# A change to a kernel

A Trainium2 kernel in raw Bass for eight cores. Each change is traced through the code before it is run; then its result is given, and at the end why.

## The inputs

From the reference program:

~~~python
kernel_name = 'mk_recurrent_d1_jaxref_r8_6a5a20'
~~~

The reference program's inputs, by name, type and shape, before any split over the cores:

~~~text
L0_attn_hidden_states: float32 [4, 1024, 256]
L0_attn_Wq: float32 [256, 2048]
L0_attn_bq: float32 [2048]
L0_attn_Wcmp: float32 [256, 1]
L0_attn_bcmp: float32 [1]
L0_attn_Wk: float32 [256, 128]
L0_attn_bk: float32 [128]
L0_attn_Wv: float32 [256, 128]
L0_attn_bv: float32 [128]
L0_attn_Wlk: float32 [256, 2048]
L0_attn_blk: float32 [2048]
L0_attn_Wlv: float32 [256, 2048]
L0_attn_blv: float32 [2048]
L0_attn_qn_w: float32 [128]
L0_attn_kn_w: float32 [128]
L0_attn_Wo: float32 [2048, 256]
L0_attn_bo: float32 [256]
L0_ffn_W1: float32 [1024, 256]
L0_ffn_W2: float32 [256, 1024]
L0_ffn_W3: float32 [1024, 256]
~~~

## The kernel

This version passes the check below. Parts that the changes do not touch are left out, as marked.

~~~python
from contextlib import ExitStack
import concourse.bass as bass
from concourse import mybir
F32, F16, BF16 = mybir.dt.float32, mybir.dt.float16, mybir.dt.bfloat16
ALU, ACT, AX = mybir.AluOpType, mybir.ActivationFunctionType, mybir.AxisListType
B, S, HID, NH, D, FF = 4, 1024, 256, 16, 128, 1024
CORES = 8
PARTS = CORES // B
P = 128
RATIO, TOPK = 4, 8
HALF = D // 4
ROT = 2 * HALF
KC = HID // P
NT = S // P
OWN = S // PARTS
QT = OWN // P
KVR = OWN + P
KT = KVR // P
KV0 = S - KVR
C = S // RATIO
CT = P // RATIO
CPAD = C - QT * CT
FC = FF // P
W = 512
TILES = NH * QT
K0, Q, K1, V0, V1 = range(5)
KSPLIT, VSPLIT = KVR // 2, 3 * P
PIECE = {K0: (1, 0, KSPLIT), Q: (0, P, OWN), K1: (1, KSPLIT, KVR - KSPLIT),
         V0: (2, 0, VSPLIT), V1: (2, VSPLIT, KVR - VSPLIT)}
# ... lines 30 to 36 stand in the diff
FWHT_SCALE = float(FF) ** -0.5
EXP = ACT.Exp
LOG_EXP = "natural_log_exp_and_others"
def layout(parts):
# ... lines 41 to 45 left out
SM, SM_COLS = layout((("wk", KC * D), ("wv", KC * D), ("bv", 2 * D), ("bo", HID), ("wcmp", HID), ("bias", NH * 4),
                      ("bk", 1), ("bk_turned", 1), ("bcmp", 1), ("qw", 1), ("kw", 1)))
CS, CS_COLS = layout((("ident", P), ("group", CT), ("had", P)))
BF, BF_COLS = layout((("ident", P), ("mask_l", 2 * 2 * P), ("mask_s", QT * C)))
TAB = KVR + C
# ... lines 51 to 57 left out
START, LAST = -1, TILES + LAG_PV + 1
# ... lines 59 to 63 left out
HW = OWN // HALVES
HT = HW // P
GROUP = ((0, 4), (4, 8), (8, 12), (12, 14), (14, 16))
def timetable():
    jobs = {m: [] for m in range(START - 1, LAST)}
# ... lines 69 to 72 left out
        jobs[m].sort(key=lambda j: (j[0] not in SUMMED, j[0] not in (V0, V1), j[1], j[0]))
    jobs[START - 1] = [(i, 0) for i in (K0, K1, Q, SK0, SK1, SQ)] + [(K0, 1), (Q, 1), (SK0, 1), (V0, 0)]
    for kind, steps in STEPS.items():
# ... lines 76 to 82 left out
BUTTERFLY_STEPS = (5, 8, 11, 14, 17, 19)
# ... lines 84 to 89 left out
def program(nc, x, xown, wqkv, wo, w1t, w3t, w2t, small, consts, spread, tables, masks, out):
    ctx = ExitStack()
    with ctx:
        def sb(name, shape, dt):
            return ctx.enter_context(nc.sbuf_tensor(name, shape, dt))
        def bank(name):
            return ctx.enter_context(nc.psum_tensor(name, [P, W], F32))
        def sem(name):
            return ctx.enter_context(nc.semaphore(name))
# ... lines 99 to 102 left out
        stg = [sb("stage0", [P, KC * FF], F32), sb("stage1", [P, KC * FF], F32)]
        xio = stg[0][:, 0:QT * HID].rearrange("p (t h) -> p t h", t=QT)
# ... lines 105 to 118 left out
        def ctx_of(u, cols):
            return by_heads[u // (NH // 2)][:, u % (NH // 2), cols]
        first, _ = layout((("x", NT * HID), ("cos", TAB), ("sin", TAB)))
# ... lines 122 to 124 left out
        xnh, xnl = sb("xnh", [P, KC, KVR], F16), sb("xnl", [P, KC, KVR], F16)
        WST = 3
        wst_ = sb("wst", [P, WST * 3 * KC * D], F32)
        wst = wst_[:, :].rearrange("p (u a k d) -> p u a k d", u=WST, a=3, k=KC)
        wch, wcl = sb("wch", [P, 2, 3, KC, D], F16), sb("wcl", [P, 2, 3, KC, D], F16)
        bvh = sb("bvh", [P, NH], F32)
# ... lines 131 to 137 stand in the diff
        sq = scratch[:, 3 * PROJ_COLS:4 * PROJ_COLS]
        rk = sb("rk", [P, 2, KSPLIT], F32)
        RB = 3
        rq, nrq = sb("rq", [P, RB, QT], F32), sb("nrq", [P, RB, QT], F32)
# ... lines 142 to 148 stand in the diff
        c_spread = scrap("spread", CT)
        c_lw = scrap("lw", CT).rearrange("p (r t) -> p r t", r=RATIO)
        c_gm, c_gs, c_gr = scrap("gm", CT), scrap("gs", CT), scrap("gr", CT)
        c_bd = scrap("bd").rearrange("p (t c) -> p t c", t=NT)
# ... lines 153 to 170 stand in the diff
        def cst(name, rows=slice(0, P)):
            a, b = CS[name]
            return cs[rows, a:b]
        ident = cst("ident")
        wk = par("wk").rearrange("p (k d) -> p k d", k=KC)
        wv = par("wv").rearrange("p (k d) -> p k d", k=KC)
        bias = par("bias")
        def head_bias(u, i, rows=slice(0, P)):
            return bias[rows, u * 4 + i:u * 4 + i + 1]
        J = [bank("proj0"), bank("proj1"), bank("proj2")]
# ... lines 181 to 186 stand in the diff
        x_in = [sem("x_in0"), sem("x_in1"), sem("x_in2")]
        w_in = [sem("w_in%d" % i) for i in range(WST)]
        w2_in, wo_in, xr_in, o_out = sem("w2_in"), sem("wo_in"), sem("xr_in"), sem("o_out")
        stage_in = [sem("stage_in%d" % i) for i in range(2)]
        set_done, cos_ready, tabk_ready, tabq_ready = (
            sem("set_done"), sem("cos_ready"), sem("tabk_ready"), sem("tabq_ready"))
        had_step, had_done = sem("had_step"), sem("had_done")
        stage_hi, stage_lo, bv_done = sem("stage_hi"), sem("stage_lo"), sem("bv_done")
        ln_stats, ln_aggr, ln_log, ln_rstd, xn_rows = (
            sem("ln_stats"), sem("ln_aggr"), sem("ln_log"), sem("ln_rstd"), sem("xn_rows"))
        xt_done, xth_done, xtl_done = sem("xt_done"), sem("xth_done"), sem("xtl_done")
        lg_done, lt_done, c_step, lw_sub, lw_exp, lw_done, wt_done, bd_done, ent_done, ent_copied = (
            sem("lg_done"), sem("lt_done"), sem("c_step"), sem("lw_sub"), sem("lw_exp"), sem("lw_done"),
            sem("wt_done"), sem("bd_done"), sem("ent_done"), sem("ent_copied"))
        ck_done, cv_done, ck_sq, ck_ss, ck_log, ck_rstd, ck_step, comp_done = (
            sem("ck_done"), sem("cv_done"), sem("ck_sq"), sem("ck_ss"), sem("ck_log"), sem("ck_rstd"),
            sem("ck_step"), sem("comp_done"))
        wqk_hi, wqk_lo, wv_hi, wv_lo = sem("wqk_hi"), sem("wqk_lo"), sem("wv_hi"), sem("wv_lo")
        proj_done, proj_used, square_done, v_done = (
            sem("proj_done"), sem("proj_used"), sem("square_done"), sem("v_done"))
        k_log, q_log, krstd_done, q_rstd, qrstd_done = (
            sem("k_log"), sem("q_log"), sem("krstd_done"), sem("q_rstd"),
            sem("qrstd_done"))
        sum_done, k_norm, lo_done = sem("sum_done"), sem("k_norm"), sem("lo_done")
        hi_done = {K0: sem("k0_hi_done"), Q: sem("q_hi_done"), K1: sem("k1_hi_done")}
# ... lines 212 to 224 stand in the diff
            return CPAD + CT * (t + 1)
        def split_tile(m):
            return divmod(m, QT)
        def low_place(u, i):
            return u * ROPED + ((K0, Q, K1) if u else (K0, K1, Q)).index(i)
        def k_place(u, i):
            return u * 2 + (K0, K1).index(i)
        ROWS = ((KV0 // P, KV0 // P + 4), (KV0 // P + 4, NT), (0, KV0 // P))
        GROUPS = ((3, 4, 5, 6), (7,), (0, 1, 2))
        STAGED = ((w1t, w1h, w1l, 0), (w3t, w3h, w3l, 1))
        SCH = KC * FF // W
        PREP = {m: n * SCH + i for n, steps in enumerate(PREP_STEPS) for i, m in enumerate(steps)}
        def staged_parts(n):
            _, h, l, buf = STAGED[n // SCH]
            cols = slice(n % SCH * W, (n % SCH + 1) * W)
            flat = "p a b -> p (a b)"
            return h[:, :, :].rearrange(flat)[:, cols], l[:, :, :].rearrange(flat)[:, cols], \
                stg[buf][:, n % SCH * W:(n % SCH + 1) * W]
        CONTEXT_AFTER = {u * QT + QT - 1: u for u in range(NH - 1)} | {(NH - 1) * QT + t: NH - 1 + t for t in range(QT)}
# ... lines 244 to 249 stand in the diff
        block = ctx.enter_context(nc.Block())
        @block.sync
        def _(sp):
            def load_rows(n):
                a, b = ROWS[n]
                sp.dma_start(xrow[:, a:b, :],
                             x[a * P:b * P, :].rearrange("(t p) h -> p t h", p=P)).then_inc(x_in[n], 16)
            def load_head(u):
                if u >= WST:
                    sp.wait_ge(wqk_lo, u - WST + 1)
                    sp.wait_ge(wv_lo, u - WST + 1)
                sp.dma_start(wst[:, u % WST, :, :, :].rearrange("p a k d -> p (a k d)"),
                             wqkv[u * P:u * P + P, :]).then_inc(w_in[u % WST], 16)
            def load_staged(n):
                src, _, _, buf = STAGED[n]
                sp.dma_start(stg[buf][:, :], src).then_inc(stage_in[n], 16)
            load_rows(0)
            sp.dma_start(cs[:, :], consts).then_inc(consts_in, 16)
            load_rows(1)
            load_rows(2)
            load_head(0)
            sp.dma_start(sml[:, :], small).then_inc(small_in, 16)
            sp.dma_start(cos_in[0:ROT, :], tables[0:ROT, :]).then_inc(tables_in, 16)
            sp.dma_start(sin_in[:, :], tables[ROT:2 * ROT, :]).then_inc(tables_in, 16)
            load_staged(0)
            load_head(1)
            sp.dma_start(c_spread, spread).then_inc(spread_in, 16)
# ... lines 277 to 291 stand in the diff
            sp.wait_ge(o_out, 16 * QT)
        @block.gpsimd
        def _(pool):
            def weights_low(u, v):
                pool.wait_ge(wv_hi if v else wqk_hi, u + 1)
                which = slice(2, 3) if v else slice(0, 2)
                flat = "p a k d -> p (a k d)"
                pool.tensor_tensor(wcl[:, u % 2, which, :, :].rearrange(flat),
                                   wst[:, u % WST, which, :, :].rearrange(flat),
                                   wch[:, u % 2, which, :, :].rearrange(flat),
                                   ALU.subtract).then_inc(wv_lo if v else wqk_lo, 1)
            def rope_sum(u, i):
                pool.wait_ge(proj_used, PIECES[i, u] + 1)
                pool.tensor_tensor(rot[0:ROT, u % 2, AT[i]], rot[0:ROT, u % 2, AT[i]], rot2[:, AT[i]],
                                   ALU.add).then_inc(sum_done, 1)
            def k_scale(u, i):
                pool.wait_ge(krstd_done, k_place(u, i) + 1)
                pool.wait_ge(sum_done, low_place(u, i) + 1)
                pool.tensor_tensor(rot[:, u % 2, AT[i]], rot[:, u % 2, AT[i]], rk[:, int(i == K1), :],
                                   ALU.mult).then_inc(k_norm, 1)
            def low(u, i):
                isk, a, n = PIECE[i]
                h, l = ((qh, ql), (kh, kl))[isk]
                cols = slice(a, a + n) if isk else slice(0, OWN)
# ... lines 316 to 327 stand in the diff
                pool.wait_ge(s_done, (len(GROUP) - 2) * QT + t + 1)
                pool.tensor_tensor(sums[:, t, :], sums[:, t, :], gate[:, t, :], ALU.mult).then_inc(z_done, 1)
                pool.wait_ge(z_done, t + 1)
                pool.tensor_tensor(xio[:, t, :], xio[:, t, :], sums[:, t, :], ALU.add).then_inc(base_done, 1)
            def staged_low(n):
                h, l, src = staged_parts(n)
                pool.wait_ge(stage_hi, n + 1)
                pool.tensor_tensor(l, src, h, ALU.subtract).then_inc(stage_lo, 1)
            def hadamard_stage(n, minus):
                src, dst = stg[n % 2], stg[1 - n % 2]
                r = (1 << n) * HID
                a = src[:, :].rearrange("p (g two r) -> p g two r", two=2, r=r)
                o = dst[:, :].rearrange("p (g two r) -> p g two r", two=2, r=r)
                if n:
                    pool.wait_ge(had_step, 2 * n)
                else:
                    pool.wait_ge(w2_in, 16)
                    pool.wait_ge(stage_lo, 2 * SCH)
                if minus:
                    pool.tensor_tensor(o[:, :, 1, :], a[:, :, 0, :], a[:, :, 1, :], ALU.subtract).then_inc(had_step, 1)
                else:
                    pool.tensor_tensor(o[:, :, 0, :], a[:, :, 0, :], a[:, :, 1, :], ALU.add).then_inc(had_step, 1)
# ... lines 350 to 359 left out
            pool.memset(eps_c[:, 0:1], LN_EPS)
            pool.memset(eps_c[:, 1:2], RMS_EPS)
            pool.memset(eps_c[:, 2:3], RMS_EPS * D).then_inc(set_done, 1)
            pool.memset(ones_f[:, :], 1.0).then_inc(set_done, 1)
# ... lines 364 to 370 stand in the diff
            pool.tensor_scalar(tabc[:, 0, :], cos_in[:, :], par("qw"), None, ALU.mult).then_inc(tabq_ready, 1)
            pool.tensor_scalar(tabs[0:ROT, :], sin_in[:, :], par("qw", slice(0, ROT)), None,
                               ALU.mult).then_inc(tabq_ready, 1)
            staged_low(0)
# ... lines 375 to 383 left out
            low(0, Q)
            weights_low(0, 1)
            rope_sum(1, K0)
            for n in range(2, SCH):
# ... lines 388 to 395 stand in the diff
                            do[task](u)
                if (n := PREP.get(m)) is not None:
                    staged_low(n)
                if m in BUTTERFLY_STEPS:
                    hadamard_stage(*divmod(BUTTERFLY_STEPS.index(m), 2))
                for kind, n in JOBS.get(m - 1, ()):
                    if kind == WOUT and n // QT == len(GROUP) - 2:
                        base(n % QT)
        @block.scalar
        def _(act):
            def weights_high(u, v):
                act.wait_ge(w_in[u % WST], 16 * (u // WST + 1))
                if u >= 2:
                    act.wait_ge(proj_done, PLACE[V1 if v else K1, u - 2] + 1)
                which = slice(2, 3) if v else slice(0, 2)
                flat = "p a k d -> p (a k d)"
                act.activation(wch[:, u % 2, which, :, :].rearrange(flat), wst[:, u % WST, which, :, :].rearrange(flat),
                               ACT.Copy).then_inc(wv_hi if v else wqk_hi, 1)
            def squares(u, i):
                act.wait_ge(proj_done, PLACE[i, u] + 1)
                isk, _, n = PIECE[i]
                act.activation(sq[:, AT[i]], bank_of(i, u)[:, 0:n], ACT.Square,
                               bias=head_bias(u, isk)).then_inc(square_done, 1)
# ... lines 419 to 426 stand in the diff
                act.wait_ge(proj_done, PLACE[kind, u] + 1)
                if n >= 2:
                    act.wait_ge(k_norm, n - 1)
                act.activation(to, bank_of(kind, u)[:, 0:KSPLIT], ACT.Ln, bias=eps_c[:, 1:2],
                               scale=1.0 / D).then_inc(k_log, 1)
                act.wait_ge(k_log, n + 1)
                act.activation(to, to, EXP, scale=-0.5).then_inc(krstd_done, 1)
            def q_factors(u):
                act.wait_ge(proj_done, PLACE[SQ, u] + 1)
                act.activation(nrq[:, u % RB, :], bank_of(SQ, u)[:, 0:QT], ACT.Ln,
                               bias=eps_c[:, 2:3]).then_inc(q_log, 1)
                act.wait_ge(q_log, u + 1)
                act.activation(rq[:, u % RB, :], nrq[:, u % RB, :], EXP, scale=-0.5).then_inc(q_rstd, 1)
            def q_negate(u):
                act.wait_ge(q_rstd, u + 1)
                act.activation(nrq[:, u % RB, :], rq[:, u % RB, :], ACT.Copy, scale=-1.0).then_inc(qrstd_done, 1)
            def exps(m):
# ... lines 444 to 459 stand in the diff
                act.activation(w2f[:, 2 * n:2 * n + 2, :].rearrange("p a b -> p (a b)"), bank_of(HAD, n)[:, :],
                               ACT.Copy).then_inc(had_done, 1)
            steps = [0]
            def logistic(to, of, scale, done):
                act.activation(to, of, EXP, scale=-scale).then_inc(logistic_step, 1)
                act.wait_ge(logistic_step, steps[0] + 1)
                act.activation(to, to, ACT.Ln, bias=ones_f[:, 0:1]).then_inc(logistic_step, 1)
                act.wait_ge(logistic_step, steps[0] + 2)
                act.activation(to, to, EXP, scale=-1.0).then_inc(done, 1)
                steps[0] += 2
            def hidden_gate(n):
# ... lines 471 to 474 left out
                logistic(f_th[:, n % 2, :], bank_of(FFU, n)[:, 0:HW], 1.0, th_done)
            def output_gate(t):
                place = PLACE[DOWN, t]
                act.wait_ge(proj_done, place + 1)
# ... lines 479 to 497 stand in the diff
                act.activation(h, src, ACT.Copy).then_inc(stage_hi, 1)
            def norm_factors(n):
                a, b = GROUPS[n][0], GROUPS[n][-1] + 1
                act.wait_ge(ln_aggr, sum(len(g) for g in GROUPS[:n + 1]))
                act.activation(lnr[:, a:b], lnm[:, a:b, 1], ACT.Ln, bias=eps_c[:, 0:1]).then_inc(ln_log, 1)
                act.wait_ge(ln_log, n + 1)
                act.activation(lnr[:, a:b], lnr[:, a:b], EXP, scale=-0.5).then_inc(ln_rstd, 1)
            def rows_high(n):
                g, k = divmod(n, KC)
                act.wait_ge(xt_done, n + 1)
                cols = slice(0, W) if g == 0 else slice(W, KVR)
                act.activation(xnh[:, k, cols], (SC, T)[g][k][:, 0:cols.stop - cols.start],
                               ACT.Copy).then_inc(xth_done, 1)
            def block_exp():
                act.wait_ge(lw_sub, 1)
                act.activation(c_lw[:, :, :], c_lw[:, :, :], EXP).then_inc(lw_exp, 1)
            def copy_entries():
                act.wait_ge(ent_done, 2)
                act.activation(c_ent[:, :, :].rearrange("p k c -> p (k c)"), T[1][:, :],
                               ACT.Copy).then_inc(ent_copied, 1)
# ... lines 518 to 538 left out
            act.activation(tabc[:, 1, :], cos_in[:, :], ACT.Copy, scale=par("kw")).then_inc(tabk_ready, 1)
            act.activation(tabs[ROT:2 * ROT, :], sin_in[:, :], ACT.Copy,
                           scale=par("kw", slice(0, ROT))).then_inc(tabk_ready, 1)
# ... lines 542 to 549 left out
            act.activation(bvh[:, :], bias[:, 2:NH * 4:4], ACT.Copy, scale=0.5).then_inc(bv_done, 1)
# ... lines 551 to 556 left out
            q_negate(0)
            squares(1, Q)
            compressed_norms()
            k_factors(1, K0)
# ... lines 561 to 568 stand in the diff
                    now = lambda task: m == step_of(task, u)
                    if now("weights qk high"):
                        weights_high(u, 0)
                    if now("factors K1"):
# ... lines 573 to 579 left out
                for kind, n in JOBS[m]:
                    if kind in (V0, V1):
                        v_rows(n, kind)
                    elif kind in (K0, Q, K1):
                        squares(n, kind)
                    elif kind not in (WOUT, *SUMMED):
                        {HAD: hadamard_rows, FFU: hidden_gate, DOWN: output_gate}[kind](n)
                if (n := CONTEXT_AFTER.get(m - LAG_PV)) is not None:
                    context(n)
                for u in range(NH):
                    if m == step_of("negated Q", u):
                        q_negate(u)
                if (n := PREP.get(m)) is not None:
                    staged_high(n)
# ... lines 594 to 601 stand in the diff
                isk, a, n = PIECE[i]
                if u == 0:
                    dve.wait_ge(tabk_ready if isk else tabq_ready, 2)
                dve.wait_ge(square_done, low_place(u, i) + 1)
# ... lines 606 to 609 left out
                bank_, pos = bank_of(i, u), slice(a, a + n)
                dve.scalar_tensor_tensor(rot[:, u % 2, AT[i]], bank_[:, 0:n], head_bias(u, isk), tabc[:, isk, pos],
                                         ALU.add, ALU.mult)
                for to, of in ((0, HALF), (HALF, 0)):
                    at = slice(isk * ROT + of, isk * ROT + of + HALF)
                    ins = dve.scalar_tensor_tensor(
                        rot2[to:to + HALF, AT[i]], bank_[of:of + HALF, 0:n], head_bias(u, 3 * isk, at),
                        tabs[at, pos], ALU.add, ALU.mult)
                ins.then_inc(proj_used, 1)
            def high(u, i):
                isk, a, n = PIECE[i]
                if isk:
                    dve.wait_ge(k_norm, k_place(u, i) + 1)
                else:
# ... lines 624 to 629 stand in the diff
                dve.wait_ge(scores_done, m + 1)
                if t == 0:
                    dve.wait_ge(qrstd_done, u + 1)
                by_itself(dve)
                dve.max(st[:, i, 0:TOPK], SC[i][:, 0:ns]).then_inc(top8_done, 1)
                dve.tensor_tensor_reduce(sloc[:, i, :], SC[i][:, C:W], mask_l[:, min(t, 1), :],
                                         1.0, -3.0e38, ALU.add, ALU.max, st[:, i, 8:9]).then_inc(locmax_done, 1)
            def mark(m):
                t, i = m % QT, m % 2
                ns = sparse_cols(t)
                dve.wait_ge(top8_done, m + 1)
                by_itself(dve)
                dve.match_replace(marked[:, i, 0:ns], st[:, i, 0:TOPK], SC[i][:, 0:ns], PICKED)
            def shift(m):
                (u, t), i = split_tile(m), m % 2
                dve.wait_ge(locmax_done, m + 1)
                dve.tensor_scalar(nm[:, i, :], st[:, i, 0:9:8], 0.1 * NEG, nrq[:, u % RB, t:t + 1], ALU.max,
                                  ALU.mult).then_inc(max_done, 1)
            def select(m):
# ... lines 649 to 655 stand in the diff
                dve.wait_ge(sum_sel, m + 1)
                dve.tensor_scalar(den[:, i, :], den[:, i, :], DEN_MIN, 2.0, ALU.max, ALU.mult).then_inc(den_done, 1)
            def factors(m):
                dve.wait_ge(den_done, m + 1)
                dve.reciprocal(rden[:, m % QT, :], den[:, m % 2, :]).then_inc(sel_done, 1)
# ... lines 661 to 668 left out
            def normalise_rows(n):
                dve.wait_ge(ln_rstd, n + 1)
                for t in GROUPS[n]:
                    dve.tensor_scalar(xrow[:, t, :], xrow[:, t, :], lnm[:, t, 0:1], lnr[:, t:t + 1], ALU.subtract,
                                      ALU.mult).then_inc(xn_rows, 1)
            def rows_low(n):
                g, k = divmod(n, KC)
                dve.wait_ge(xth_done, n + 1)
                cols = slice(0, W) if g == 0 else slice(W, KVR)
# ... lines 678 to 706 left out
            def block_diagonal():
                dve.wait_ge(wt_done, 1)
                dve.tensor_tensor(c_bd[:, :, :], X[:, WT].rearrange("p (t o) -> p t o", o=1).broadcast_to([P, NT, CT]),
                                  cst("group").rearrange("p (o c) -> p o c", o=1).broadcast_to([P, NT, CT]),
                                  ALU.mult).then_inc(bd_done, 1)
            ends = slice(KVR, TAB)
            two = "p a b -> p (a b)"
            def rotate_entries():
                dve.wait_ge(tabk_ready, 2)
                dve.wait_ge(ck_sq, 1)
                dve.scalar_tensor_tensor(c_t1[:, :], SC[0][:, 0:C], par("bk"), tabc[:, 1, ends], ALU.add,
                                         ALU.mult).then_inc(ck_step, 1)
                for to, of in ((0, HALF), (HALF, 0)):
                    at = slice(ROT + of, ROT + of + HALF)
                    ins = dve.scalar_tensor_tensor(c_t2[to:to + HALF, :], SC[0][of:of + HALF, 0:C], par("bk_turned", at),
                                                   tabs[at, ends], ALU.add, ALU.mult)
                ins.then_inc(ck_step, 1)
                dve.wait_ge(ck_step, 2)
                dve.tensor_tensor(c_t1[0:ROT, :], c_t1[0:ROT, :], c_t2[:, :], ALU.add).then_inc(ck_step, 1)
            def compressed_keys():
                dve.wait_ge(ck_rstd, 1)
                dve.wait_ge(ck_step, 3)
                dve.tensor_tensor(c_t1[:, :], c_t1[:, :], c_rk[:, :], ALU.mult).then_inc(ck_step, 1)
                dve.wait_ge(ck_step, 4)
                dve.tensor_copy(ckh[:, :], c_t1[:, :]).then_inc(ck_step, 1)
                dve.wait_ge(ck_step, 5)
# ... lines 733 to 740 stand in the diff
                if n:
                    dve.wait_ge(hid_done, n)
                dve.tensor_tensor(f_a[:, :], f_th[:, n % 2, :], bank_[:, 0:HW], ALU.mult).then_inc(gate_done, 1)
                dve.wait_ge(gate_done, n + 1)
                if n >= FC and n % FC == 0:
                    dve.wait_ge(proj_done, PLACE[DOWN, n // FC * HT - 1] + 1)
                dve.tensor_tensor(hid[:, n % FC, :], f_a[:, :], bank_[:, HW:2 * HW], ALU.mult).then_inc(hid_done, 1)
            def gating(t):
                dve.wait_ge(fth_done, t + 1)
                dve.scalar_tensor_tensor(gate[:, t, :], bank_of(DOWN, t)[:, 0:HID], FWHT_SCALE, f_g[:, :], ALU.mult,
                                         ALU.mult).then_inc(y_done, 1)
            def attention_sum(n):
# ... lines 753 to 757 left out
                dve.tensor_tensor(sums[:, t, :], bank_of(WOUT, n)[:, 0:HID], before, ALU.add).then_inc(s_done, 1)
# ... lines 759 to 784 left out
            high(0, K1)
            high(0, Q)
            rope(1, K0)
            rotate_entries()
# ... lines 789 to 794 stand in the diff
                    select(m - LAG_SEL)
                if new:
                    top8(m)
                if sel:
                    guard(m - LAG_SEL)
                if new:
                    mark(m)
                if sel:
                    factors(m - LAG_SEL)
                if new:
                    shift(m)
                for u in range(NH):
                    if u and m == step_of("high K0", u):
                        high(u, K0)
                        high(u, Q)
                for kind, n in JOBS[m]:
                    if kind in (K0, Q, K1):
# ... lines 812 to 817 stand in the diff
                    result(t - 1)
            result(QT - 1)
        @block.tensor
        def _(pe):
            def split_product(out_, lhs, rhs, start, stop):
                pairs = ((lhs[0], rhs[0]), (lhs[0], rhs[1]), (lhs[1], rhs[0]))
                for n, (l, r) in enumerate(pairs):
                    ins = pe.matmul(out_, l, r, start=start and n == 0, stop=stop and n == 2)
                return ins
            def project(u, i):
# ... lines 828 to 832 left out
                if what < 2:
                    for k in range(KC):
                        ins = split_product(bank_[:, 0:n], (wch[:, b, what, k, :], wcl[:, b, what, k, :]),
                                            (xnh[:, k, a:a + n], xnl[:, k, a:a + n]), k == 0, k == KC - 1)
                else:
                    for r in range(n // P):
                        rows = slice(a + r * P, a + r * P + P)
                        for k in range(KC):
                            ins = split_product(bank_[:, r * P:r * P + P], (xnh[:, k, rows], xnl[:, k, rows]),
# ... lines 842 to 848 left out
            def q_sums(u, kind):
                bank_ = turn_of(kind, u)
                pe.wait_ge(square_done, low_place(u, Q) + 1)
                for t in range(QT):
                    a = AT[Q].start + t * P
                    ins = pe.matmul(bank_[:, t:t + 1], sq[:, a:a + P], ones_f[:, 0:1], start=True, stop=True)
                ins.then_inc(proj_done, 1)
            def scores(m):
                (u, t), i, b = split_tile(m), m % 2, m // QT % 2
                ns = sparse_cols(t)
# ... lines 859 to 861 left out
                    pe.wait_ge(scores_used, m - 1)
                rows = slice(t * P, t * P + P)
                q = (qh[:, b, rows], ql[:, b, rows])
                split_product(SC[i][:, 0:ns], q, (ckh[:, 0:ns], ckl[:, 0:ns]), True, False)
# ... lines 866 to 895 stand in the diff
                pe.wait_ge(xn_rows, sum(len(q) for q in GROUPS[:g + 1]))
                for r, t in enumerate(GROUPS[g]):
                    ins = pe.transpose((SC, T)[g][k][:, r * P:r * P + P], xrow[:, t, k * P:k * P + P], ident)
                ins.then_inc(xt_done, 1)
            def turn_logits():
                pe.wait_ge(lg_done, NT)
                for r in range(RATIO):
                    ins = pe.matmul(X[0:CT, r * NT:r * NT + NT], cs[:, CS["ident"][0] + r:CS["ident"][1]:RATIO],
                                    c_lg[:, :], start=True, stop=True)
                ins.then_inc(lt_done, 1)
            def weights_by_row():
                pe.wait_ge(spread_in, 16)
                pe.wait_ge(lw_done, 1)
                for r in range(RATIO):
                    ins = pe.matmul(X[:, WT], c_spread[:, r * P:r * P + P], c_lw[:, r, :], start=(r == 0),
                                    stop=(r == RATIO - 1))
                ins.then_inc(wt_done, 1)
            def entries(tiles):
                pe.wait_ge(bd_done, 1)
                for t in tiles:
                    for k in range(KC):
                        a = k * C + t * CT
                        ins = pe.matmul(T[1][:, a:a + CT], xrow[:, t, k * P:k * P + P], c_bd[:, t, :], start=True,
                                        stop=True)
                ins.then_inc(ent_done, 1)
            def compressed_keys():
                pe.wait_ge(ent_copied, 1)
                for k in range(KC):
                    ins = pe.matmul(SC[0][:, 0:C], wk[:, k, :], c_ent[:, k, :], start=(k == 0), stop=(k == KC - 1))
                ins.then_inc(ck_done, 1)
            def compressed_values():
                for e in range(C // P):
                    for k in range(KC):
                        ins = pe.matmul(SC[1][:, e * D:e * D + D], c_ent[:, k, e * P:e * P + P], wv[:, k, :],
# ... lines 930 to 949 left out
            def up(n):
# ... lines 951 to 955 left out
                rows = slice(P + half * HW, P + half * HW + HW)
                for i, (wh, wl) in enumerate(((w1h, w1l), (w3h, w3l))):
                    for k in range(KC):
                        ins = split_product(bank_[:, i * HW:i * HW + HW], (wh[:, k, hcol], wl[:, k, hcol]),
                                            (xnh[:, k, rows], xnl[:, k, rows]), k == 0, k == KC - 1)
                ins.then_inc(proj_done, 1)
            def down(t):
                bank_ = turn_of(DOWN, t)
                rows = slice(t % HT * P, t % HT * P + P)
                pe.wait_ge(hid_done, (t // HT + 1) * FC)
                pe.wait_ge(had_done, KC * FF // W)
                for j in range(FC):
                    ins = pe.matmul(bank_[:, 0:HID], hid[:, j, rows], w2f[:, j, :], start=(j == 0), stop=(j == FC - 1))
                ins.then_inc(proj_done, 1)
            def attention_out(n):
# ... lines 971 to 973 left out
                rows = slice(t * P, t * P + P)
# ... lines 975 to 978 left out
                for h in range(a, b):
                    ins = pe.matmul(bank_[:, 0:HID], ctx_of(h, rows), wof[:, h, :], start=(h == a), stop=(h == b - 1))
# ... lines 981 to 1014 left out
            for m in range(START, LAST):
                if m == -1:
                    pe.wait_ge(comp_done, 1)
                    pe.wait_ge(masks_in, 16)
                    scores(0)
                if m == 0:
                    pe.wait_ge(comp_done, 2)
                for kind, n in JOBS[m]:
                    if kind in PIECE:
                        project(n, kind)
                    elif kind in SUMMED:
                        (q_sums if kind == SQ else k_sums)(n, kind)
                    else:
# ... lines 1028 to 1035 stand in the diff
    import numpy as np
    f4 = np.float32
    rows = np.roll(np.arange(S), OWN * (PARTS - 1 - part))
    inv = f4(1) / (10000.0 ** (np.arange(HALF) * (2.0 / ROT))).astype(f4)
    where = np.concatenate([rows[KV0:], rows[RATIO - 1::RATIO]]).astype(f4)
# ... lines 1041 to 1044 left out
    def put(name, v):
        a, _ = CS[name]
# ... lines 1047 to 1068 left out
    spread = np.concatenate([(p == RATIO * e.T + r).astype(f4) for r in range(RATIO)], 1)
    return out, spread, tables, masks
def kernel(**inputs):
# ... lines 1072 to 1076 left out
    rows = lambda w: np.ascontiguousarray(w.reshape(-1, P, w.shape[1]).transpose(1, 0, 2).reshape(P, -1))
# ... lines 1078 to 1094 left out
    for core in range(CORES):
        b, part = divmod(core, PARTS)
        consts, spread, tables, masks = shape_constants(part)
# ... lines 1098 to 1106 left out
~~~

## The check

Each version is built for the chip and then run in the instruction-level simulator with its race detector on. The run must end, and the outputs must be finite and agree with the reference within bounds. A version can fail by a data race, a semaphore race, a deadlock, NaN or inf, wrong values, a read of memory that it has not written, or a refusal by the build. The simulator fills memory that was never written with NaN and refuses most reads of bytes that still belong to an earlier tile.

## Change 1, to the kernel above

~~~diff
--- before.py
+++ after.py
@@ -30,7 +30,7 @@
 AT = {K0: slice(0, KSPLIT), K1: slice(KSPLIT, KVR), Q: slice(KVR, KVR + OWN)}
 ROPED = 3
 PROJ_COLS = KVR + OWN
-LAG_EXP, LAG_SEL, LAG_SCALE, LAG_TURN, LAG_PV = 1, 2, 3, 4, 5
+LAG_EXP, LAG_SEL, LAG_SPLIT, LAG_PV = 1, 2, 3, 5
 RMS_EPS, LN_EPS, DEN_MIN = 1e-6, 1e-5, 1e-9
 NEG = -1e30
 PICKED = 1e30
@@ -131,7 +131,7 @@
         qh, ql = sb("qh", [P, 2, OWN], F16), sb("ql", [P, 2, OWN], F16)
         kh, kl = sb("kh", [P, 2, KVR], F16), sb("kl", [P, 2, KVR], F16)
         VB = 3
-        vf = sb("vf", [P, VB, KT, D], F32)
+        vh, vl = sb("vh", [P, VB, KT, D], F16), sb("vl", [P, VB, KT, D], F16)
         scratch = sb("scratch", [P, 4 * PROJ_COLS], F32)
         rot = scratch[:, 0:2 * PROJ_COLS].rearrange("p (b c) -> p b c", b=2)
         rot2 = scratch[0:ROT, 2 * PROJ_COLS:3 * PROJ_COLS]
@@ -142,7 +142,7 @@
         lns, lnm, lnr = sb("lns", [P, NT, 6], F32), sb("lnm", [P, NT, 2], F32), sb("lnr", [P, NT], F32)
         early, _ = layout((("dot", 2 * HID), ("bd", NT * CT), ("ent", KC * C), ("sq", C), ("rk", C),
                            ("t1", C), ("t2", C), ("lw", RATIO * NT), ("lg", NT), ("gm", NT), ("gs", NT), ("gr", NT),
-                           ("spread", RATIO * P)))
+                           ("spread", RATIO * P), ("cv", C // P * D)))
         def scrap(name, rows=P):
             return ctx_b[0:rows, early[name][0]:early[name][1]]
         c_dot, c_lg = scrap("dot").rearrange("p (b h) -> p b h", b=2), scrap("lg")
@@ -153,18 +153,22 @@
         c_ent = scrap("ent").rearrange("p (k c) -> p k c", k=KC)
         c_sq, c_rk, c_t1, c_t2 = scrap("sq"), scrap("rk"), scrap("t1"), scrap("t2", ROT)
         ckh, ckl = sb("ckh", [P, C], F16), sb("ckl", [P, C], F16)
-        cvf = sb("cvf", [P, C // P, D], F32)
+        c_cv = scrap("cv").rearrange("p (e d) -> p e d", e=C // P)
+        cvh, cvl = sb("cvh", [P, C // P, D], F16), sb("cvl", [P, C // P, D], F16)
         sloc = sb("sloc", [P, 2, 2 * P], F32)
         marked = sb("marked", [P, 2, C], F32)
         es = sb("es", [P, 2, C], F32)
         st = sb("st", [P, 2, 10], F32)
         nm = sb("nm", [P, 2, 2], F32)
         den, rden = sb("den", [P, 2, 2], F32), sb("rden", [P, 4, 2], F32)
-        prob = sb("prob", [P, 4, W], F32)
-        pt = sb("pt", [P, 2, W], F32)
+        PB, TB = 3, 3
+        prob = sb("prob", [P, PB, W], F32)
+        halves = sb("halves", [P, QT, 2, W], F16)
+        pt = sb("pt", [P, TB, 2, W // P, P], F16)
         hid = sb("hid", [P, FC, HW], F32)
         f_th, f_a = sb("f_th", [P, 2, HW], F32), sb("f_a", [P, HW], F32)
-        f_g, f_z = sb("f_g", [P, HID], F32), sb("f_z", [P, QT, HID], F32)
+        f_g = sb("f_g", [P, HID], F32)
+        f_z = hid[:, 0:QT, :]
         def par(name, rows=slice(0, P)):
             a, b = SM[name]
             return sml[rows, a:b]
@@ -181,6 +185,7 @@
         SC = [bank("score0"), bank("score1")]
         T = [bank("turn0"), bank("turn1")]
         X = bank("context")
+        CX = [X, T[0]]
         LG, WT = slice(0, RATIO * NT), slice(RATIO * NT, RATIO * NT + NT)
         consts_in, small_in, tables_in, spread_in, masks_in = (
             sem("consts_in"), sem("small_in"), sem("tables_in"), sem("spread_in"), sem("masks_in"))
@@ -212,13 +217,15 @@
         scores_done, scores_used, top8_done, locmax_done, max_done, exp_done = (
             sem("scores_done"), sem("scores_used"), sem("top8_done"), sem("locmax_done"), sem("max_done"),
             sem("exp_done"))
-        sum_sel, den_done, sel_done, p_ready, turned, pt_ready, pv_done, ctx_done = (
-            sem("sum_sel"), sem("den_done"), sem("sel_done"), sem("p_ready"), sem("turned"), sem("pt_ready"),
+        sum_sel, den_done, sel_done, p_high, p_ready, pv_done, ctx_done = (
+            sem("sum_sel"), sem("den_done"), sem("sel_done"), sem("p_high"), sem("p_ready"),
             sem("pv_done"), sem("ctx_done"))
+        turned = [sem("turned%d" % i) for i in range(TB)]
+        v_high = sem("v_high")
         th_done, gate_done, hid_done = sem("th_done"), sem("gate_done"), sem("hid_done")
         fth_done, y_done, s_done, z_done, base_done, tile_done = (
             sem("fth_done"), sem("y_done"), sem("s_done"), sem("z_done"), sem("base_done"), sem("tile_done"))
-        psc_ready, logistic_step = sem("psc_ready"), sem("logistic_step")
+        logistic_step = sem("logistic_step")
         def bank_of(kind, n):
             return J[PLACE[kind, n] % len(J)]
         def sparse_cols(t):
@@ -244,6 +251,8 @@
         def context_part(n):
             u, t = min(n, NH - 1), n - (NH - 1)
             return (u, slice(t * P, t * P + P), u * QT + t) if t >= 0 else (u, slice(0, OWN), u * QT + QT - 1)
+        def wait_turned(eng, m):
+            eng.wait_ge(turned[m % TB], 16 * (m // TB + 1))
         paced = {nc.vector.engine: sem("dve_paced"), nc.gpsimd.engine: sem("pool_paced")}
         def by_itself(eng):
             eng.sem_inc(paced[eng.engine], 1)
@@ -277,15 +286,26 @@
             sp.dma_start(mask_words[:, :], masks).then_inc(masks_in, 16)
             load_staged(1)
             load_head(2)
-            for u in range(WST, NH):
-                load_head(u)
-                if u == WST:
-                    sp.wait_ge(stage_lo, SCH)
-                    sp.dma_start(stg[0][:, :], w2t).then_inc(w2_in, 16)
-                if u == WST + 1:
+            def turn(m):
+                sp.wait_ge(p_ready, m + 1)
+                if m >= TB:
+                    sp.wait_ge(pv_done, m - TB + 1)
+                sp.dma_start_transpose(pt[:, m % TB, :, :, :].rearrange("p h n q -> p (h n) q"),
+                                       halves[:, m % QT, :, :].rearrange("p h k -> p (h k)")
+                                       ).then_inc(turned[m % TB], 16)
+            sp.wait_ge(stage_lo, SCH)
+            sp.dma_start(stg[0][:, :], w2t).then_inc(w2_in, 16)
+            for m in range(START, LAST):
+                for u in range(WST, NH):
+                    if m == QT * (u - WST) - 1:
+                        load_head(u)
+                if m == 4:
                     sp.dma_start(wof[:, :, :].rearrange("p h d -> p (h d)"), wo).then_inc(wo_in, 16)
-            sp.wait_ge(had_step, 6)
-            sp.dma_start(xio[:, :, :], xown.rearrange("(t p) h -> p t h", p=P)).then_inc(xr_in, 16)
+                if m == BUTTERFLY_STEPS[-1] + 1:
+                    sp.wait_ge(had_step, 6)
+                    sp.dma_start(xio[:, :, :], xown.rearrange("(t p) h -> p t h", p=P)).then_inc(xr_in, 16)
+                if 0 <= m - LAG_SPLIT < TILES:
+                    turn(m - LAG_SPLIT)
             for t in range(QT):
                 sp.wait_ge(tile_done, t + 1)
                 sp.dma_start(out[t * P:t * P + P, :], xio[:, t, :]).then_inc(o_out, 16)
@@ -316,12 +336,14 @@
                 pool.wait_ge(hi_done[i], u + 1)
                 pool.tensor_tensor(l[:, u % 2, cols], rot[:, u % 2, AT[i]], h[:, u % 2, cols],
                                    ALU.subtract).then_inc(lo_done, 1)
-            def scale(m):
+            def probabilities_low(m):
                 t = m % QT
-                pool.wait_ge(sel_done, m + 1)
-                by_itself(pool)
-                pool.tensor_scalar(prob[:, t, C:W], prob[:, t, C:W], rden[:, t, 1:2], 1.0,
-                                   ALU.mult, ALU.mult).then_inc(p_ready, 1)
+                ns = sparse_cols(t)
+                pool.wait_ge(p_high, m + 1)
+                for cols, i in ((slice(0, ns), 0), (slice(C, W), 1)):
+                    ins = pool.scalar_tensor_tensor(halves[:, t, 1, cols], prob[:, m % PB, cols], rden[:, t, i:i + 1],
+                                                    halves[:, t, 0, cols], ALU.mult, ALU.subtract)
+                ins.then_inc(p_ready, 1)
             def base(t):
                 pool.wait_ge(y_done, QT)
                 pool.wait_ge(xr_in, 16)
@@ -364,7 +386,7 @@
             pool.wait_ge(set_done, 2)
             pool.memset(cos_in[ROT:P, :], 1.0).then_inc(cos_ready, 1)
             pool.wait_ge(cos_ready, 1)
-            pool.memset(prob[:, :, :], 0.0).then_inc(set_done, 1)
+            pool.memset(halves[:, :, :, :], 0.0).then_inc(set_done, 1)
             weights_low(0, 0)
             pool.wait_ge(tables_in, 32)
             pool.wait_ge(small_in, 16)
@@ -388,8 +410,8 @@
                 staged_low(n)
             weights_low(2, 0)
             for m in range(START, LAST):
-                if 0 <= m - LAG_SCALE < TILES:
-                    scale(m - LAG_SCALE)
+                if 0 <= m - LAG_SPLIT < TILES:
+                    probabilities_low(m - LAG_SPLIT)
                 for u in range(NH):
                     for task in TASKS:
                         if m == step_of(task, u):
@@ -419,8 +441,8 @@
             def v_rows(u, i):
                 act.wait_ge(proj_done, PLACE[i, u] + 1)
                 _, a, n = PIECE[i]
-                act.activation(vf[:, u % VB, a // P:(a + n) // P, :].rearrange("p t d -> p (t d)"),
-                               bank_of(i, u)[:, 0:n], ACT.Copy).then_inc(v_done, 1)
+                act.activation(vh[:, u % VB, a // P:(a + n) // P, :].rearrange("p t d -> p (t d)"),
+                               bank_of(i, u)[:, 0:n], ACT.Copy).then_inc(v_high, 1)
             def k_factors(u, i):
                 n, kind = k_place(u, i), SK0 if i == K0 else SK1
                 to = rk[:, int(i == K1), :]
@@ -444,16 +466,22 @@
                 (u, t), i = split_tile(m), m % 2
                 ns = sparse_cols(t)
                 act.wait_ge(max_done, m + 1)
+                if m >= PB:
+                    act.wait_ge(p_ready, m - PB + 1)
                 act.activation(es[:, i, 0:ns], SC[i][:, 0:ns], EXP, bias=nm[:, i, 0:1],
                                scale=rq[:, u % RB, t:t + 1]).then_inc(scores_used, 1)
-                act.activation(prob[:, t, C:W], sloc[:, i, :], EXP, bias=nm[:, i, 1:2],
+                act.activation(prob[:, m % PB, C:W], sloc[:, i, :], EXP, bias=nm[:, i, 1:2],
                                scale=rq[:, u % RB, t:t + 1], accum_out=den[:, i, 1:2]).then_inc(exp_done, 1)
-            def scale(m):
+            def probabilities_high(m):
                 t = m % QT
                 ns = sparse_cols(t)
                 act.wait_ge(sel_done, m + 1)
-                act.activation(prob[:, t, 0:ns], prob[:, t, 0:ns], ACT.Copy,
-                               scale=rden[:, t, 0:1]).then_inc(psc_ready, 1)
+                if m >= QT:
+                    wait_turned(act, m - QT)
+                for cols, i in ((slice(0, ns), 0), (slice(C, W), 1)):
+                    ins = act.activation(halves[:, t, 0, cols], prob[:, m % PB, cols], ACT.Copy,
+                                         scale=rden[:, t, i:i + 1])
+                ins.then_inc(p_high, 1)
             def hadamard_rows(n):
                 place = PLACE[HAD, n]
                 act.wait_ge(proj_done, place + 1)
@@ -479,19 +507,13 @@
                 if t:
                     act.wait_ge(y_done, t)
                 logistic(f_g[:, :], bank_of(DOWN, t)[:, 0:HID], FWHT_SCALE, fth_done)
-            def turned_rows(m):
-                i = m % 2
-                act.wait_ge(turned, m + 1)
-                if m >= 2:
-                    act.wait_ge(pv_done, m - 1)
-                act.activation(pt[:, i, :], T[i][:, :], ACT.Copy).then_inc(pt_ready, 1)
             def high_k1(u):
                 act.wait_ge(k_norm, k_place(u, K1) + 1)
                 act.activation(kh[:, u % 2, KSPLIT:KVR], rot[:, u % 2, AT[K1]], ACT.Copy).then_inc(hi_done[K1], 1)
             def context(n):
                 u, cols, last = context_part(n)
                 act.wait_ge(pv_done, last + 1)
-                act.activation(ctx_of(u, cols), X[:, cols], ACT.Identity, bias=bvh[:, u:u + 1]).then_inc(ctx_done, 1)
+                act.activation(ctx_of(u, cols), CX[u % 2][:, cols], ACT.Identity, bias=bvh[:, u:u + 1]).then_inc(ctx_done, 1)
             def staged_high(n):
                 h, _, src = staged_parts(n)
                 act.wait_ge(stage_in[n // SCH], 16)
@@ -561,8 +583,8 @@
             v_rows(0, V0)
             weights_high(2, 0)
             for m in range(START, LAST):
-                if 0 <= m - LAG_SCALE < TILES:
-                    scale(m - LAG_SCALE)
+                if 0 <= m - LAG_SPLIT < TILES:
+                    probabilities_high(m - LAG_SPLIT)
                 if 0 <= m - LAG_EXP < TILES:
                     exps(m - LAG_EXP)
                 for u in range(NH):
@@ -594,8 +616,6 @@
                 for u in range(1, NH):
                     if m == step_of("high K1", u):
                         high_k1(u)
-                if 0 <= m - LAG_TURN < TILES:
-                    turned_rows(m - LAG_TURN)
         @block.vector
         def _(dve):
             def rope(u, i):
@@ -624,6 +644,13 @@
                     dve.wait_ge(sum_done, low_place(u, i) + 1)
                 cols = slice(a, a + n) if isk else slice(0, OWN)
                 dve.tensor_copy((qh, kh)[isk][:, u % 2, cols], rot[:, u % 2, AT[i]]).then_inc(hi_done[i], 1)
+            def v_low(u, i):
+                dve.wait_ge(v_high, u * 2 + (V0, V1).index(i) + 1)
+                _, a, n = PIECE[i]
+                tiles = slice(a // P, (a + n) // P)
+                flat = "p t d -> p (t d)"
+                dve.tensor_tensor(vl[:, u % VB, tiles, :].rearrange(flat), bank_of(i, u)[:, 0:n],
+                                  vh[:, u % VB, tiles, :].rearrange(flat), ALU.subtract).then_inc(v_done, 1)
             def top8(m):
                 (u, t), i = split_tile(m), m % 2
                 ns = sparse_cols(t)
@@ -649,7 +676,7 @@
                 t, i = m % QT, m % 2
                 ns = sparse_cols(t)
                 dve.wait_ge(exp_done, m + 1)
-                dve.scalar_tensor_tensor(prob[:, t, 0:ns], marked[:, i, 0:ns], 0.5 * PICKED, es[:, i, 0:ns],
+                dve.scalar_tensor_tensor(prob[:, m % PB, 0:ns], marked[:, i, 0:ns], 0.5 * PICKED, es[:, i, 0:ns],
                                          ALU.is_ge, ALU.mult, accum_out=den[:, i, 0:1]).then_inc(sum_sel, 1)
             def guard(m):
                 i = m % 2
@@ -733,8 +760,12 @@
                 dve.tensor_tensor(ckl[:, :], c_t1[:, :], ckh[:, :], ALU.subtract).then_inc(comp_done, 1)
             def compressed_values():
                 dve.wait_ge(cv_done, 1)
-                dve.tensor_tensor(cvf[:, :, :].rearrange(two), SC[1][:, 0:2 * D], par("bv"),
-                                  ALU.add).then_inc(comp_done, 1)
+                dve.tensor_tensor(c_cv[:, :, :].rearrange(two), SC[1][:, 0:2 * D], par("bv"),
+                                  ALU.add).then_inc(ck_step, 1)
+                dve.wait_ge(ck_step, 6)
+                dve.tensor_copy(cvh[:, :, :], c_cv[:, :, :]).then_inc(ck_step, 1)
+                dve.wait_ge(ck_step, 7)
+                dve.tensor_tensor(cvl[:, :, :], c_cv[:, :, :], cvh[:, :, :], ALU.subtract).then_inc(comp_done, 1)
             def hidden(n):
                 bank_ = bank_of(FFU, n)
                 dve.wait_ge(th_done, n + 1)
@@ -789,6 +820,7 @@
             compressed_keys()
             rope(1, Q)
             compressed_values()
+            v_low(0, V0)
             for m in range(START, LAST):
                 sel, new = 0 <= m - LAG_SEL < TILES, 0 <= m < TILES
                 if sel:
@@ -812,6 +844,8 @@
                         rope(n, kind)
                     elif kind in (FFU, DOWN, WOUT) and (kind, n) not in LAST_SHARES:
                         {FFU: hidden, DOWN: gating, WOUT: attention_sum}[kind](n)
+                    elif kind in (V0, V1):
+                        v_low(n, kind)
             for t in range(QT):
                 last_share(t)
                 if t:
@@ -866,30 +900,18 @@
                 pe.matmul(SC[i][:, 0:ns], identb[:, :], mask_s[:, t, 0:ns], start=False, stop=True)
                 keys = slice(t * P, t * P + 2 * P)
                 split_product(SC[i][:, C:W], q, (kh[:, b, keys], kl[:, b, keys]), True, True).then_inc(scores_done, 1)
-            def turn(m):
-                t, i = m % QT, m % 2
-                pe.wait_ge(p_ready, m + 1)
-                pe.wait_ge(psc_ready, m + 1)
-                if m >= 2:
-                    pe.wait_ge(pt_ready, m - 1)
-                for n in range(W // P):
-                    cols = slice(n * P, n * P + P)
-                    ins = pe.matmul(T[i][:, cols], prob[:, t, cols], ident, start=(n == 0),
-                                    stop=(n == W // P - 1), is_transpose=True)
-                ins.then_inc(turned, 1)
             def values(m):
-                (u, t), i, b = split_tile(m), m % 2, m // QT % VB
-                pe.wait_ge(pt_ready, m + 1)
+                (u, t), i, b = split_tile(m), m % TB, m // QT % VB
+                wait_turned(pe, m)
                 if t in (0, 2):
                     pe.wait_ge(v_done, u * 2 + (t == 2) + 1)
-                if u and (t == 0 or u == NH - 1):
-                    pe.wait_ge(ctx_done, u + t)
-                jobs = [(P, cvf[:, 0, :]), (sparse_cols(t) - P, cvf[:, 1, :]), (P, vf[:, b, t, :]),
-                        (P, vf[:, b, t + 1, :])]
-                for n, (rows, v) in enumerate(jobs):
-                    cols = slice(n * P, n * P + P)
-                    ins = pe.matmul(X[:, t * P:t * P + P], v[0:rows, :], pt[0:rows, i, cols], start=(n == 0),
-                                    stop=(n == len(jobs) - 1))
+                if u >= 2 and t == 0:
+                    pe.wait_ge(ctx_done, u - 1)
+                jobs = [(cvh[:, 0, :], cvl[:, 0, :]), (cvh[:, 1, :], cvl[:, 1, :]),
+                        (vh[:, b, t, :], vl[:, b, t, :]), (vh[:, b, t + 1, :], vl[:, b, t + 1, :])]
+                for n, v in enumerate(jobs):
+                    ins = split_product(CX[u % 2][:, t * P:t * P + P], v, (pt[:, i, 0, n, :], pt[:, i, 1, n, :]),
+                                        n == 0, n == len(jobs) - 1)
                 ins.then_inc(pv_done, 1)
             def turn_rows(n):
                 g, k = divmod(n, KC)
@@ -1028,8 +1050,6 @@
                         {HAD: hadamard, FFU: up, DOWN: down, WOUT: attention_out}[kind](n)
                 if 0 <= m - LAG_PV < TILES:
                     values(m - LAG_PV)
-                if 0 <= m - LAG_TURN < TILES:
-                    turn(m - LAG_TURN)
                 if 0 < m + 1 < TILES:
                     scores(m + 1)
 def shape_constants(part):
~~~

### Trace

1. Hunks in order.
- LAG_SCALE and LAG_TURN give way to LAG_SPLIT = 3.
- `vf` becomes `vh`, `vl`. Scrap gains "cv". `cvf` becomes `c_cv`, `cvh`, `cvl`.
- `prob` goes to 3 slots, `halves` is new, and `pt` becomes 3 slots of F16. `f_z` now lies over `hid[:, 0:QT, :]`.
- `CX = [X, T[0]]` is new. New semaphores are `p_high`, `turned[3]` and `v_high`. `psc_ready` and `pt_ready` are gone.
- SP gets a step loop with `turn`, head loads, wo and xown, and the w2 load stands ahead of it.
- Pool `scale` becomes `probabilities_low`, and the memset moves from `prob` to `halves`.
- ACT gets `v_high` and `probabilities_high`, `turned_rows` is dropped, and `context` reads `CX`.
- DVE gets `v_low`, the `prob` slot changes, and `compressed_values` becomes three operations.
- PE drops `turn`, and `values` becomes split F16 products with fewer `ctx_done` waits.

2. Sizes. QT = 4, C = 256, CT = 32, CPAD = 128, so ns = 160, 192, 224, 256. Bytes per partition: V keeps 7680 and compressed V keeps 1024. `prob` goes 8192 to 6144, `halves` adds 8192, `pt` goes 4096 to 6144, and `f_z` frees 4096. The net is +4096. The total cannot be formed, because many allocations and overlays are left out. Scrap adds up to 2880 + 256 = 3136 columns. If `ctx_b` holds eight heads of OWN columns it has 4096, though its declaration is left out.

3. `prob` slots. exps(3), at ACT step 4, waits `p_ready, m - PB + 1` = 1, raised by probabilities_low(0) at Pool step 3. That one waits `p_high` 1 from ACT step 3, which precedes step 4. In the middle, exps(30) waits for 28, which is low(27), the old owner of slot 0. At the end, exps(63) waits for 61, which is low(60). DVE select writes after `exp_done`, so it inherits this order. Columns ns to C of `prob` are never read now, so the lost memset leaves no NaN path.

4. `rden` has four slots. factors(m) overwrites the factors of m-4. It follows exp_done(m), whose ACT instruction waited for low(m-3), so both readers of m-4 are finished.

5. `halves`. Could ACT overwrite what the transpose is reading? high(4) calls `wait_turned(act, 0)`: turned[0] >= 16. high(63) waits for turn 59, slot 59 % 3 = 2, value 16*20 = 320. Pool writes the low half only after `p_high`, hence after the same wait. Tails beyond ns stay zero from the memset, since slot t always has the same ns. That memset is earlier in Pool's stream than every `p_ready` increment, and the `p_ready` wait stands before each DMA.

6. Semaphore race on `turned`? Turns m and m+3 share one. turn(m+3) waits `pv_done` m+1, and values(m) itself waited for the full 16 of turn m. No increment of the later DMA can fill the earlier count. This is the one-semaphore-per-in-flight-slot rule of the Trainium skill's DMA page. `pt` slot reuse is guarded by the same wait.

7. Transpose legality. The issue is on SP and the dtype is two bytes. The source is [128, 1024] and the destination [128, 8, 128] in SBUF. The Trainium skill's DMA page asks for HWDGE, SBUF destination, partitions a multiple of 16 and 32-byte alignment. Slot steps are 2048 bytes, and base alignment depends on the allocator, which is unseen. Block c = h*4 + n gives out[p, c, q] = in[q, c*128 + p], matching `pt[:, i, h, n, :]`. All transposes go on one stream, so the two-stream corruption does not arise.

8. SP order as a deadlock question. w2t now waits `stage_lo` 4 before head 3 loads. Pool's prologue produces four lows (0, the left-out 1, then 2 and 3) before `weights_low(2, 0)`, and these need no head 3. load_head(4) stands at step 3 and needs head 1's lows; load_head(15) at step 47 needs head 12's. V0 of head 0 is projected at step -2; the exact table for the later heads is left out. The first turn consumer is values(0) at PE step 5. xown at step 20 waits `had_step` 6, finished by Pool in step 19, which needs turn 13 at most. No cycle appears.

9. V path. ACT writes `vh` and raises `v_high`. DVE waits `u * 2 + index + 1`, reads the same J bank, then raises `v_done`. The bank's reads are therefore serial, and a later project that waits on `v_done` covers both. The release wait is left out, but its increment now comes from the later reader. The V job sorts ahead of FFU, DOWN and WOUT, so ACT reaches it without needing a later DVE job. In the prologue, DVE's v_low(0, V0) comes last and ACT's v_rows(0, V0) needs nothing after it.

10. Compressed V. `ck_step` reaches 5 in compressed_keys, and the new waits take 6 and 7. `comp_done` still reaches 2 only at the end, after the SC[1] read, and PE waits for 2 at m = 0 before scores(1) writes SC[1]. All 128 rows of `cvh[:, 1, :]` are written, and the extra rows multiply zero tails.

11. `values` products are (vh, ph), (vh, pl), (vl, ph), with start only on the first. Clearing bits at each t leaves the data of the other columns alone. T[0]'s prologue readers finish long before values(4) at step 9. For u >= 2 at t = 0, `ctx_done` >= u-1 means heads 0 to u-2 are copied, which frees CX[u % 2]: u = 2 waits 1, u = 15 waits 14.

12. Head 15 is the dangerous place. The old wait was `ctx_done, u + t` also for t = 1, 2, 3. Now context(15) on ACT at step 65 reads T[0][:, 0:128] while values(61) at PE step 66 may write T[0][:, 128:256], a same-bank pair. Does something else order them? PE runs JOBS[m] before values. LAST = 70 makes step 69 the last, one after values(63) at 68. That fits output shares of head group (14, 16) at steps 66 + t. Such a share reads `ctx_of(15, rows t)`, so it must wait for `ctx_done` 16 + t. At 66 it orders context(15) before values(61), at 67 context(16) before values(62), and at 68 context(17) before values(63). The timetable and attention_out's wait are left out. The reading is an inference, not a printed closing.

13. `f_z` over `hid`. Its uses are left out. If they belong to the closing last_share and result, every down product is finished, because gating follows DOWN's proj_done. HW = 256 gives matching shape [P, 4, 256].

14. Pool's `scalar_tensor_tensor` takes F32, a pointer scalar, and F16 in and out, all in SBUF. The argument order matches DVE's calls, and mixed dtypes already occur in Pool `low`. The Trainium skill does not say whether Pool takes this form. The dropped `by_itself(pool)` was only a `sem_inc`, with no wait on it printed.

15. Weighing. No printed line gives a certain fault. The possible ones are a bank conflict at head 15 if the last shares come later than inferred, then a refusal for space or for the Pool operation. The riskiest new access is values(61) on T[0], closed by the output share ahead of it on PE. The forecast is a pass.

Verdict before the run: it passes the check (chance of passing: 70 in 100).

### Result

The version was refused by the build.

~~~text
ValueError: I-387: Engine Pool is invalid for TensorScalarPtr instruction. Must be DVE. A scalar_tensor_tensor runs only on the Vector engine (DVE), and the compiler refuses the program. Use nc.vector.scalar_tensor_tensor
  line 1124, in kernel: program(nc, *aps, out)
  line 313, in program: @block.gpsimd
  line 414, in _: probabilities_low(m - LAG_SPLIT)
  line 344, in probabilities_low: ins = pool.scalar_tensor_tensor(halves[:, t, 1, cols], prob[:, m % PB, cols], rden[:, t, i:i + 1],
~~~

## Trying a fix

The build refuses the call at line 344, reached from `probabilities_low(m - LAG_SPLIT)` at line 414: `pool.scalar_tensor_tensor` runs only on DVE. Step 14 of the trace took the operation for legal from its operands. The change set this off by replacing Pool's `scale`, a `tensor_scalar`, with one fused multiply and subtract. The repair has to form `prob * rden - high` on legal terms, after `p_high` and before `p_ready`. Pool already runs a pointer-scalar `tensor_scalar` and a mixed-dtype `tensor_tensor`, so two stages keep the work there. Scaling `prob` in place is free once `p_high` shows that ACT has read it. The second stage reads the first one's output, so it needs a counted wait, as `base` has. The other printed `scalar_tensor_tensor` calls are on `dve`.

~~~diff
--- before.py
+++ after.py
@@ -222,5 +222,5 @@
             sem("pv_done"), sem("ctx_done"))
         turned = [sem("turned%d" % i) for i in range(TB)]
-        v_high = sem("v_high")
+        v_high, p_scaled = sem("v_high"), sem("p_scaled")
         th_done, gate_done, hid_done = sem("th_done"), sem("gate_done"), sem("hid_done")
         fth_done, y_done, s_done, z_done, base_done, tile_done = (
@@ -341,7 +341,13 @@
                 ns = sparse_cols(t)
                 pool.wait_ge(p_high, m + 1)
+                by_itself(pool)
                 for cols, i in ((slice(0, ns), 0), (slice(C, W), 1)):
-                    ins = pool.scalar_tensor_tensor(halves[:, t, 1, cols], prob[:, m % PB, cols], rden[:, t, i:i + 1],
-                                                    halves[:, t, 0, cols], ALU.mult, ALU.subtract)
+                    ins = pool.tensor_scalar(prob[:, m % PB, cols], prob[:, m % PB, cols], rden[:, t, i:i + 1], 1.0,
+                                             ALU.mult, ALU.mult)
+                ins.then_inc(p_scaled, 1)
+                pool.wait_ge(p_scaled, m + 1)
+                for cols in (slice(0, ns), slice(C, W)):
+                    ins = pool.tensor_tensor(halves[:, t, 1, cols], prob[:, m % PB, cols], halves[:, t, 0, cols],
+                                             ALU.subtract)
                 ins.then_inc(p_ready, 1)
             def base(t):
~~~

Both new Pool forms occur in the passing kernel. `p_scaled` rises once per tile, matching its wait, and `exps` reuses a `prob` slot only after `p_ready`, so the in-place write stays inside the slot's life. No memory is added, one semaphore is. What remains is whatever the refusal hid: the head 15 bank order, `f_z` over `hid`, the transpose layout and likely releases of the projection banks. These rest on left-out lines and hold the chance down. Chance of passing: 69 in 100.

The patched version failed with a data race.

~~~text
PsumBankConflict: PSUM bank conflict (core 0): PE WRITE(turn0) and the earlier Activation READ(turn0) both use PSUM bank 5, partitions 0-31, and nothing orders them: the earlier instruction is Activation instruction #599 and engine PE is only synchronized with Activation instructions through #593. Two engines may not access one 2048-byte PSUM bank within the same 32-partition quadrant at the same time, reads included and whether or not their bytes overlap (here partitions 0-127 on Activation and 0-127 on PE): the bank is one single-ported RAM per partition and the hardware does not arbitrate. On trn2 the NEFF runs to completion and NRT reports TRAINIUM_NC_ERROR_TYPE_PSUM_COLLISION (NRT_EXEC_COMPLETED_WITH_ERR, code 1004), a colliding read can return corrupted data and a colliding Activation or DVE write is mostly dropped; measured for every pairing of a PE write, an Activation read or write and a DVE read or write in one block, clean across quadrants and across banks. Order the two with a semaphore wait, or put them on different banks. (neuron-cc's scheduler fences such pairs, in a p
~~~

### A second try, on top of the first

The refusal is gone; the first patch held, and a fault that it hid now shows. Bank `turn0` is `T[0]`, and `CX[u % 2]` gives it to head 15. Earlier heads are copied once, after their last tile. Head 15 is copied tile by tile: `context(15)` reads `T[0][:, 0:128]` after `values(60)`, while `values(61)` may write columns 128 to 256. The message puts PE behind Activation #593 and the read at #599; its end is cut. Step 12 named this pair, yet trusted an unprinted output share. The change dropped the waits `ctx_done` u + t for t = 1 to 3. Heads 0 to 14 raise the count to 15 and each part of head 15 adds one, so `values` needs 16, 17 and 18 there.

~~~diff
--- before.py
+++ after.py
@@ -914,4 +914,6 @@
                 if u >= 2 and t == 0:
                     pe.wait_ge(ctx_done, u - 1)
+                if u == NH - 1 and t:
+                    pe.wait_ge(ctx_done, u + t)
                 jobs = [(cvh[:, 0, :], cvl[:, 0, :]), (cvh[:, 1, :], cvl[:, 1, :]),
                         (vh[:, b, t, :], vl[:, b, t, :]), (vh[:, b, t + 1, :], vl[:, b, t + 1, :])]
~~~

The wait for 16 puts `values(61)` behind `context(15)`, and 17 and 18 do the same for the next two tiles. Each context part waits only for values already issued, and the passing kernel had these same counts, so no cycle is expected. Between heads, the wait at t = 0 still frees the alternate bank. The risk left lies in the closing steps, where `f_z` shares bytes with `hid`, and in the comparison of the values. Chance of passing: 82 in 100.

The patched version passed the check.

The run confirms both repairs together: Pool's two-stage low half and the `ctx_done` waits of head 15. The run of the first patch had already shown the refusal gone. The patched version was not run on a chip. The patch cures the fault. It gives up the fused operation on Pool, and `values` of tiles 61 to 63 can no longer overlap the context copy before each.

## Why change 1 failed

Two rules decide the case. The first comes from the build's message: a fused `scalar_tensor_tensor` belongs to the Vector engine alone, so Pool's first call is refused while the program is being built, and no shape, semaphore or data plays a part. Before the change Pool used `tensor_scalar` with a `rden` scalar here.

The second showed once that was mended. The Trainium skill's PSUM page says that two engines may not access one bank within the same 32-partition quadrant at once, even in disjoint columns. Two banks in `CX` keep one head's products apart from the copy of the head before, but not the tiles of head 15 from the copies of that head's own earlier tiles, which use the same bank. Before the change the condition `u and (t == 0 or u == NH - 1)` covered those tiles.

On a chip. The build refuses this version, so no program exists and nothing reaches a chip.

The trace in hindsight. Step 14 went wrong. It accepted Pool's `scalar_tensor_tensor` because "the argument order matches DVE's calls" and Pool `low` mixes dtypes. `low` is a `tensor_tensor`, and an argument order on DVE says nothing about Pool. Step 15 was wrong that no printed line gives a certain fault, since the `pool.scalar_tensor_tensor` call is one. It named the refusal as possible and still ranked it below an access to `T[0]`. The printed code gave the warning: every other printed `scalar_tensor_tensor` is a `dve.` call.

Step 14 was right that `by_itself` is only a `sem_inc`: the hunk prints the kernel's lines 244 to 249, and the next line of the kernel is `block = ctx.enter_context(nc.Block())`.

Step 12 found the second fault and then argued it away with an inferred wait of the output shares. The run with only the refusal mended raised a bank conflict between a PE write and an Activation read of `turn0`, so that inference did not order every such pair. The patched version does not depend on it: `pe.wait_ge(ctx_done, u + t)` is 16 for values(61) and covers context(15). The slot counts in steps 3 to 6 hold, and the patch's in-place scaling of `prob` on Pool also stays before `p_ready`.

To carry over. When a change replaces a Pool `tensor_scalar` with a fused `scalar_tensor_tensor`, check that Pool has that operation before tracing its waits: the build accepts it only on the Vector engine, whatever its operands. When a change drops a wait on a PSUM bank, find what in the printed code still orders the two engines there; an order inferred from left-out lines does not close the case.
